# A change to a kernel

A Trainium2 kernel in raw Bass. Each change is traced through the code before it is run; then its result is given, and at the end why.

## The inputs

From the reference program:

~~~python
kernel_name = 'mk_adaln_d1_jaxref_r8_2fb051'
~~~

The reference program's inputs, by name, type and shape:

~~~text
L0_attn_x: float32 [4, 1024, 128]
L0_attn_Wq: float32 [128, 128]
L0_attn_bq: float32 [128]
L0_attn_Wk: float32 [128, 128]
L0_attn_bk: float32 [128]
L0_attn_Wv: float32 [128, 128]
L0_attn_bv: float32 [128]
L0_attn_Wo: float32 [128, 128]
L0_attn_bo: float32 [128]
L0_ffn_wqkv: float32 [2, 128, 1536]
L0_ffn_q_scale: float32 [2, 64]
L0_ffn_k_scale: float32 [2, 64]
L0_ffn_wo: float32 [2, 512, 128]
L0_ffn_ln_g: float32 [2, 128]
L0_ffn_ln_b: float32 [2, 128]
L0_ffn_w1: float32 [2, 128, 682]
L0_ffn_b1: float32 [2, 682]
L0_ffn_w2: float32 [2, 341, 128]
L0_ffn_b2: float32 [2, 128]
L0_c: float32 [4, 128]
L0_wmod: float32 [128, 768]
~~~

## The kernel

This version passes the check below. Parts that the changes do not touch are left out, as marked.

~~~python
from contextlib import ExitStack
from itertools import chain
import numpy as np
import concourse.bass as bass
from concourse import mybir
F32 = mybir.dt.float32
BF16 = mybir.dt.bfloat16
ALU = mybir.AluOpType
ACT = mybir.ActivationFunctionType
AX = mybir.AxisListType
P = 128
B, N, D = 4, 1024, 128
H, HD = 16, 8
TOK = B * N
CH = 512
NCH = TOK // CH
TPC = CH // P
TPB = N // P
GH = 4
# ... lines 20 to 23 left out
SROWS = HD * len(QROWS)
MROWS = 3
HROWS = SROWS + MROWS
HALF = P // 2
VW = 2 * HD
ATT_SCALE = float(1.0 / np.sqrt(np.float32(HD)))
EPS = 1e-5
LH, LD = 8, 64
INNER = LH * LD
WINDOW = 64
HID = 341
HCH = ((0, 128), (128, 128), (256, HID - 256))
# ... lines 36 to 41 stand in the diff
ROOT_HALF = float(np.sqrt(0.5))
NORM_SHIFT = 16
TABLE_SET = "natural_log_exp_and_others"
# ... lines 45 to 47 left out
TURNED = GH * MROWS * TPC
OUT_INC = 16
def fill_stack(sp, t, b, j):
    for w, name in enumerate(("q_stack", "k_stack")):
        for par in range(2):
# ... lines 53 to 58 left out
    for w, rows in enumerate((QROWS, KROWS)):
        for r, part in enumerate(rows):
            sp.dma_start(t["part_rows"][w, :, r, :, bass.ds(b * N, N)],
                         t["qk_parts"][:, w, part, bass.ds(b * N, N)]).then_inc(t["parts_saved"][b], 16)
def load_heads(sp, t, b):
# ... lines 64 to 66 left out
    rows = t["head_rows"].rearrange("j (h k d) n -> k (j h) d n", h=GH, k=4)
# ... lines 68 to 102 left out
def prep_phase(nc, t, dram):
    with ExitStack() as ctx:
        def sb(name, shape, dt=F32):
            return ctx.enter_context(nc.sbuf_tensor(name, shape, dt))
        def sem(name):
            return t["first_scope"].enter_context(nc.semaphore(name))
# ... lines 109 to 111 left out
        rest = sb("a_rest", [P, 2, 2, CH])
# ... lines 113 to 147 left out
        mid_ready = sem("mid_ready")
# ... lines 149 to 159 left out
        def columns(m):
            return slice(m * CH, (m + 1) * CH)
# ... lines 162 to 265 left out
                nc.vector.tensor_copy(t["x_t"][:, columns(m)], bank_x[:, :]).then_inc(x_kept, 1)
# ... lines 267 to 310 left out
            def centre(m):
                pe.wait_ge(x_kept, m + 1)
                after(pe, v_kept, m - 1)
                nc.tensor.matmul(bank_cv[m % 2][:, :], t["center"][:, :], t["x_t"][:, columns(m)],
                                 start=True, stop=True).then_inc(centred, 1)
            def variance(m):
                pe.wait_ge(squared, m + 1)
                after(pe, log_ready, m)
                nc.tensor.matmul(bank_var[:, :], t["mean"][:, :], rstd[:, m % 2], start=True, stop=True
                                 ).then_inc(var_ready, 1)
# ... lines 321 to 362 left out
def attention_phase(nc, t, dram, prepare):
    KT = N // P
# ... lines 365 to 377 left out
    with ExitStack() as ctx:
        def sb(name, shape, dt=F32):
            return ctx.enter_context(nc.sbuf_tensor(name, shape, dt))
        def sem(name):
            return t["first_scope"].enter_context(nc.semaphore(name))
# ... lines 383 to 391 left out
        ps_max = [ctx.enter_context(nc.psum_tensor(f"ps_max{i}", [P, 2, CH], F32)) for i in range(2)]
        ps_score = [ctx.enter_context(nc.psum_tensor(f"ps_score{i}", [P, CH], F32)) for i in range(BANKS)]
        ps_out = ctx.enter_context(nc.psum_tensor("ps_out", [P, CH], F32))
# ... lines 395 to 432 left out
        for c, (at, n) in enumerate(HCH):
# ... lines 434 to 557 left out
            def keep_rows(g, c, count):
                act.wait_ge(bank_ready, count)
                act.wait_ge(rows_placed[c], ROWS_INC * g + 1)
                nc.scalar.activation(max_rows[:, c, :], ps_score[TURN % BANKS][0:TURNED, 0:P // 2].bitcast(BF16),
                                     ACT.Copy).then_inc(bank_read, 1)
# ... lines 563 to 622 left out
            nc.vector.scalar_tensor_tensor(out=first_x, in0=ps_attn, scalar=t["mod"][:, 2, 0:1], in1=first_x,
                                           op0=ALU.mult, op1=ALU.add).then_inc(t["x_updated"], 1)
# ... lines 625 to 627 left out
            nc.vector.tensor_scalar(t["xa"][:, 0, 1:CH + 1], ps_in, t["mod"][:, 4, 0:1], t["mod"][:, 3, 0:1],
                                    ALU.mult, ALU.add).then_inc(t["input_ready"], 1)
# ... lines 630 to 652 left out
            def turn_rows(g, c, count=None):
                if count is not None:
                    pe.wait_ge(bank_read, count)
                pe.wait_ge(parts_ready, 2 * g + (c + 1))
                nc.tensor.transpose(ps_score[TURN % BANKS][0:TURNED, 0:P // 2].bitcast(BF16),
                                    max_parts[:, c].rearrange("p a k n -> p (a k n)"), t["identity_bf"][:, :]
                                    ).then_inc(bank_ready, 1)
# ... lines 660 to 720 left out
                            nc.tensor.matmul(ps_in, t["center"][:, :], first_x, start=True, stop=True
                                             ).then_inc(t["in_centred"], 1)
                        if final and n == FIRST_AT + 3:
                            pe.wait_ge(t["in_squared"], 1)
                            nc.tensor.matmul(ps_in_var, t["mean"][:, :], first_sq[:, :], start=True, stop=True
                                             ).then_inc(t["in_var_ready"], 1)
# ... lines 727 to 741 left out
def after(engine, sem, count):
    if not (isinstance(count, int) and count <= 0):
        engine.wait_ge(sem, count)
def transformer_phase(nc, t, out, attend):
    with ExitStack() as ctx:
        def sb(name, shape, dt=F32):
            return ctx.enter_context(nc.sbuf_tensor(name, shape, dt))
        def sem(name):
            return ctx.enter_context(nc.semaphore(f"layer_{name}"))
        wqkv, wout, w1, w2, b1, b2, ln_g, ln_b, table, masks = (t[name] for name in (
            "wqkv", "wout", "w1", "w2", "b1", "b2", "ln_g", "ln_b", "table", "masks"))
        shifted = sb("shifted", [P, 2, CH])
# ... lines 754 to 759 left out
        unit = sb("unit", [P, 2, 2 * INNER])
# ... lines 761 to 771 left out
        heads_t = sb("heads_t", [P, 4, CH])
        x_mid = sb("x_mid", [P, 2, CH + 1])
        mid_n = sb("mid_n", [P, CH])
        minus_g = sb("minus_g", [P, DEPTH])
        mid_sq = sb("mid_sq", [P, CH])
        mid_half = sb("mid_half", [P, CH])
        mid_h = sb("mid_h", [P, CH])
        hidden = sb("hidden", [P, 3, CH])
        t["den"], t["inverse"] = t["xb"][:, 1, 1:P + 1], t["xb"][:, 1, P + 1:2 * P + 1]
        in_sq, in_rstd = t["xb"][:, 3, 1:CH + 1], t["xb"][:, 3, CH + 1:N + 1]
        ps_qk = ctx.enter_context(nc.psum_tensor("ps_qk", [P, 2 * INNER], F32))
        ps_turn = ctx.enter_context(nc.psum_tensor("ps_turn", [P, 2 * INNER], F32))
        ps_sim = ctx.enter_context(nc.psum_tensor("ps_sim", [P, 2, 512], F32))
        ps_a = ctx.enter_context(nc.psum_tensor("ps_a", [P, CH], F32))
        ps_b = ctx.enter_context(nc.psum_tensor("ps_b", [P, CH], F32))
# ... lines 787 to 794 stand in the diff
        turn_done = sem("turn_done")
        sim_done = sem("sim_done")
        probs_turned = sem("probs_turned")
# ... lines 798 to 805 left out
        unit_ready = sem("unit_ready")
        rope_step = sem("rope_step")
        rotated = sem("rotated")
# ... lines 809 to 817 left out
        heads_ready = sem("heads_ready")
        heads_kept = sem("heads_kept")
        shift_ready = [sem(f"shift_ready{i}") for i in range(2)]
        out_projected = sem("out_projected")
        mid_ready = sem("mid_ready")
        mid_centred = sem("mid_centred")
        mid_squared = sem("mid_squared")
        mid_var = sem("mid_var")
        mid_logged = sem("mid_logged")
        mid_rstd_ready = sem("mid_rstd_ready")
        mid_half_ready = sem("mid_half_ready")
        mid_step = sem("mid_step")
        mid_normed = sem("mid_normed")
        mid_h_ready = sem("mid_h_ready")
        gate_done = [sem(f"gate_done{k}") for k in range(3)]
        gate_kept = [sem(f"gate_kept{k}") for k in range(3)]
        gelu_ready = sem("gelu_ready")
        linear_done = [sem(f"linear_done{k}") for k in range(3)]
        hidden_ready = [sem(f"hidden_ready{k}") for k in range(3)]
        down_done = sem("down_done")
        x_out = sem("x_out")
# ... lines 839 to 847 left out
        total_ready = sem("total_ready")
        o_turned = sem("o_turned")
        o_kept = sem("o_kept")
        stored = [sem(f"stored{i}") for i in range(2)]
        block = ctx.enter_context(nc.Block())
        def tile(s, offset):
            return s - offset if 0 <= s - offset < TILES else None
# ... lines 855 to 865 stand in the diff
            return (t["xa"], t["xb"]) if l == 0 else (t["xb"], t["xa"])
# ... lines 867 to 876 stand in the diff
            def shift(c):
                l, b, par, at = place(c)
                src = layer_buffers(l)[0]
                if l:
                    sp.wait_ge(x_out, c - (NCH - 1))
                else:
                    sp.wait_ge(input_ready, c + 1)
                after(sp, qk_done, TPC * (c - 1))
                after(sp, v_done, TPC * (c - 1))
                for lo in (0, 64):
                    first = par * CH + (lo == 0)
# ... lines 888 to 900 left out
            for s in SLOTS:
# ... lines 902 to 904 left out
                    mix_values(tile(s, 16))
                if s == 21:
# ... lines 907 to 918 stand in the diff
                if n % TPC == 0:
                    c = n // TPC
                    pe.wait_ge(shift_ready[c % 2], 32 * (c // 2 + 1))
                after(pe, k_kept, n - 1)
                if n < 2:
                    after(pe, heads_kept, n - 4)
                    after(pe, probs_kept, n - 3)
                    after(pe, v_kept, n)
                nc.tensor.matmul(ps_v, own_rows(n), wqkv[:, n // LAYER, 2 * INNER:], start=True, stop=True
                                 ).then_inc(v_done, 1)
            def project_qk(n):
# ... lines 930 to 933 left out
                for w in range(2):
                    mm = nc.tensor.matmul(ps_qk[:, w * INNER:(w + 1) * INNER], own_rows(n),
                                          wqkv[:, n // LAYER, w * INNER:(w + 1) * INNER], start=True, stop=True)
                mm.then_inc(qk_done, 1)
            def turn_qk(n):
# ... lines 939 to 946 left out
                for k in range(8):
                    mm = nc.tensor.transpose(ps_turn[:, k * P:(k + 1) * P], turned[:, n % 2, k * P:(k + 1) * P],
                                             t["identity"][:, :])
                mm.then_inc(turn_done, 1)
            def similarity(n):
# ... lines 952 to 957 left out
                for win in range(2):
                    for bank in range(2):
                        at = slice(64 * bank, 64 * bank + 64)
# ... lines 961 to 964 left out
                for h in range(LH):
                    at = slice(64 * (h % 2), 64 * (h % 2) + 64)
                    for win in range(2):
                        first = P * i + WINDOW * win
                        mm = nc.tensor.matmul(ps_sim[64 * win:64 * win + 64, h % 2, (h // 2) * P:(h // 2 + 1) * P],
# ... lines 970 to 973 left out
            def turn_probs(n):
# ... lines 975 to 982 left out
                for h in range(LH):
                    mm = nc.tensor.transpose(ps_turn[:, h * P:(h + 1) * P], probs[:, n % 2, h, :],
                                             t["identity"][:, :])
                mm.then_inc(probs_turned, 1)
            def weigh_values(n):
# ... lines 988 to 994 left out
                for h in range(LH):
# ... lines 996 to 998 left out
                    mm = nc.tensor.matmul(out[64:P], probs_t[:, n % 2, h, 64:P], v_aug[:, i, h, :],
                                          start=True, stop=True)
                mm.then_inc(values_done, 1)
            def turn_heads(n):
                pe.wait_ge(heads_ready, n + 1)
                after(pe, probs_kept, min(n + 2, TILES))
                if n >= TILES - 1:
                    after(pe, heads_kept, n)
                    after(pe, k_kept, min(n + 3, TILES))
                    after(pe, v_kept, min(n + 5, TILES))
                for k in range(4):
                    mm = nc.tensor.transpose(ps_o[:, k * P:(k + 1) * P], heads[:, n % 2, k * P:(k + 1) * P],
                                             t["identity"][:, :])
# ... lines 1012 to 1019 stand in the diff
                    after(pe, in_squared, min(c + 4, NCH))
                    after(pe, input_ready, min(c + 4, NCH))
                    after(pe, gate_kept[1], c)
# ... lines 1023 to 1071 stand in the diff
                pe.wait_ge(mid_h_ready, c + 1)
                after(pe, gate_kept[0], c + 1)
                if c < 4:
                    after(pe, x_out, c)
                    after(pe, x_updated, min(c + 5, NCH))
# ... lines 1077 to 1105 stand in the diff
                pe.wait_ge(t["context_ready"], c // 2 + 1)
                after(pe, gate_kept[0], c - 3)
                if c < 4:
                    after(pe, x_out, c - 4)
                    after(pe, x_updated, c)
                    after(pe, hidden_ready[1], c - 4)
                    after(pe, hidden_ready[2], c - 4)
                    after(pe, mid_normed, c - 3)
                nc.tensor.matmul(ps_attn, t["wo"][:, :], t["xa"][:, c // 2, 1 + (c % 2) * CH:1 + (c % 2 + 1) * CH],
# ... lines 1115 to 1126 left out
                nc.tensor.matmul(ps_in, t["center"][:, :], t["x_t"][:, c * CH:(c + 1) * CH], start=True, stop=True
                                 ).then_inc(in_centred, 1)
            def variance_in(c):
                pe.wait_ge(in_squared, c + 1)
                after(pe, probs_kept, TPC * c - 7)
                if c < 2:
                    after(pe, in_logged, c)
                    after(pe, q_kept, TPC * c - 6)
                nc.tensor.matmul(ps_in_var, t["mean"][:, :], in_sq[:, :], start=True, stop=True
                                 ).then_inc(in_var_ready, 1)
            attend["pe"](pe)
            pe.wait_ge(input_ready, 1)
            pe.wait_ge(t["out_kept"], 2 * NG * B + 1)
            pe.wait_ge(cleared, 8)
# ... lines 1141 to 1162 stand in the diff
                    similarity(tile(s, 1))
                if tile(s, 2) is not None:
# ... lines 1165 to 1186 stand in the diff
                act.wait_ge(v_done, n + 1)
                after(act, values_done, n + 2 - V_RING)
                nc.scalar.activation(v_aug[:, n % V_RING, :, 0:LD], ps_v.rearrange("p (h d) -> p h d", h=LH),
                                     ACT.Copy).then_inc(v_kept, 1)
            def square_qk(n):
                act.wait_ge(qk_done, n + 1)
                after(act, normed_in, n)
                nc.scalar.activation(squares[:, :], ps_qk[:, :], ACT.Square).then_inc(squared, 1)
            def invert_norms(n):
                act.wait_ge(clipped_ready, n + 1)
                nc.scalar.activation(log_norm[:, n % 2, :], clipped[:, n % 2, :], ACT.Ln,
                                     scale=float(2 ** NORM_SHIFT)).then_inc(log_ready, 1)
                act.wait_ge(log_ready, n + 1)
                after(act, unit_ready, n - 1)
                nc.scalar.activation(inv_norm[:, n % 2, :], log_norm[:, n % 2, :], ACT.Exp, scale=-0.5,
                                     bias=norm_bias[:, :]).then_inc(inv_norm_ready, 1)
# ... lines 1203 to 1213 left out
            def exponentials(n):
                act.wait_ge(sim_shifted, n + 1)
                flat = probs[:, n % 2].rearrange("p h k -> p (h k)")
                nc.scalar.activation(flat, flat, ACT.Exp, scale=QK_SCALE).then_inc(exp_ready, 1)
            def keep_probs(n):
                act.wait_ge(probs_turned, n + 1)
                after(act, values_done, n - 1)
                nc.scalar.activation(probs_t[:, n % 2].rearrange("p h k -> p (h k)"), ps_turn[:, :], ACT.Copy
                                     ).then_inc(probs_kept, 1)
            def keep_heads(n):
# ... lines 1224 to 1226 left out
                        act.wait_ge(t["out_placed"][c], OUT_INC * NG * B + 1)
                after(act, out_projected, n // TPC)
                nc.scalar.activation(heads_t[:, :, (n % TPC) * P:(n % TPC + 1) * P],
# ... lines 1230 to 1258 stand in the diff
            def gelu(c):
# ... lines 1260 to 1275 stand in the diff
                nc.scalar.activation(in_sq[:, :], ps_in, ACT.Square).then_inc(in_squared, 1)
            def root_in(c):
                act.wait_ge(in_var_ready, c + 1)
                after(act, in_scaled, c)
                nc.scalar.activation(in_rstd[:, :], ps_in_var, ACT.Ln, bias=t["eps_col"][:, :]).then_inc(in_logged, 1)
                act.wait_ge(in_logged, c + 1)
                nc.scalar.activation(in_rstd[:, :], in_rstd[:, :], ACT.Exp, scale=-0.5).then_inc(in_rstd_ready, 1)
            attend["act"](act)
            act.wait_ge(cleared, 8)
# ... lines 1285 to 1330 stand in the diff
                dve.wait_ge(squared, n + 1)
                nc.vector.tensor_reduce(norms[:, n % 2, :], squares[:, :].rearrange("p (h d) -> p h d", d=LD),
                                        AX.X, ALU.add).then_inc(normed_in, 1)
# ... lines 1334 to 1338 left out
            def newton(n):
                dve.wait_ge(inv_norm_ready, n + 1)
                guess, step = inv_norm[:, n % 2, :], norms[:, n % 2, :]
                nc.vector.scalar_tensor_tensor(out=step, in0=guess, scalar=-0.5, in1=guess,
                                               op0=ALU.mult, op1=ALU.mult).then_inc(norm_step, 1)
                dve.wait_ge(norm_step, 3 * n + 1)
                nc.vector.tensor_tensor(step, step, clipped[:, n % 2, :], ALU.mult).then_inc(norm_step, 1)
# ... lines 1346 to 1373 left out
            def divide_heads(n):
                dve.wait_ge(inv_sum_ready, n + 1)
                after(dve, heads_turned, n - 1)
                nc.vector.tensor_tensor(heads[:, n % 2, :].rearrange("p (a h d) -> p a h d", a=2, d=LD),
                                        outs[:, :, :, 0:LD], share(n).broadcast_to((P, 2, 4, LD)), ALU.mult
                                        ).then_inc(heads_ready, 1)
# ... lines 1380 to 1427 stand in the diff
                dve.wait_ge(attn_projected, c + 1)
                nc.vector.scalar_tensor_tensor(out=x, in0=ps_attn, scalar=t["mod"][:, 2, b:b + 1], in1=x,
                                               op0=ALU.mult, op1=ALU.add).then_inc(x_updated, 1)
            def modulate_in(c):
                b, at = c // 2, 1 + (c % 2) * CH
                dve.wait_ge(in_rstd_ready, c + 1)
                nc.vector.tensor_tensor(ps_in, ps_in, in_rstd[:, :], ALU.mult).then_inc(in_scaled, 1)
                dve.wait_ge(in_scaled, c + 1)
                nc.vector.tensor_scalar(t["xa"][:, b, at:at + CH], ps_in, t["mod"][:, 4, b:b + 1],
                                        t["mod"][:, 3, b:b + 1], ALU.mult, ALU.add).then_inc(input_ready, 1)
            attend["dve"](dve)
            dve.wait_ge(t["out_kept"], 2 * NG * B + 1)
            nc.vector.tensor_scalar(minus_g[:, :], ln_g[:, :], -1.0, None, ALU.mult).then_inc(cleared, 1)
            nc.vector.memset(v_mix[0:64, 0, :, 0:LD], 0.0).then_inc(cleared, 1)
            nc.vector.memset(k_t[:, :, 0:WINDOW], 0.0).then_inc(cleared, 1)
            nc.vector.memset(norm_bias[:, :], float(0.5 * NORM_SHIFT * np.log(2.0))).then_inc(cleared, 1)
            nc.vector.memset(t["xb"][:, :, 0:1], 0.0).then_inc(cleared, 1)
            nc.vector.memset(x_mid[:, 0, 0:1], 0.0).then_inc(cleared, 1)
# ... lines 1446 to 1468 stand in the diff
                    invert_sums(tile(s, 3))
                if early(s, -5) is not None:
                    modulate_in(early(s, -5))
                if tile(s, 3) is not None:
# ... lines 1473 to 1486 stand in the diff
                i, l = n % TPB, n // LAYER
                x = unit[:, n % 2, :].rearrange("p (w h d) -> p w h d", w=2, d=LD)
                cos, sin = (table[:, l, part, i].rearrange("p w (a d) -> p w a d", a=1) for part in range(2))
                a_out = turned[:, n % 2, :].rearrange("p (w h d) -> p w h d", w=2, d=LD)
                b_out = turn_sin[:, :].rearrange("p (w h d) -> p w h d", w=2, d=LD)
                pool.wait_ge(unit_ready, n + 1)
                after(pool, turn_done, n - 1)
                nc.gpsimd.tensor_tensor(a_out, x, cos.broadcast_to((P, 2, LH, LD)), ALU.mult).then_inc(rope_step, 1)
                after(pool, rotated, n)
                for half in range(2):
                    d, e = half * LD // 2, (1 - half) * LD // 2
                    nc.gpsimd.tensor_tensor(b_out[:, :, :, d:d + LD // 2], x[:, :, :, e:e + LD // 2],
                                            sin[:, :, :, d:d + LD // 2].broadcast_to((P, 2, LH, LD // 2)),
                                            ALU.mult).then_inc(rope_step, 1)
                pool.wait_ge(rope_step, 3 * n + 3)
                nc.gpsimd.tensor_tensor(turned[:, n % 2, :], turned[:, n % 2, :], turn_sin[:, :], ALU.add
                                        ).then_inc(rotated, 1)
# ... lines 1504 to 1510 left out
def build(nc, dram, out):
    with ExitStack() as whole:
# ... lines 1513 to 1517 left out
        sb("center", [P, P])
        sb("mean", [P, P])
        sb("eps_col", [P, 1])
        sb("c_t", [P, B])
        sb("mod", [P, 6, B])
# ... lines 1523 to 1526 left out
        sb("x_t", [P, TOK])
        sb("wqkv", [D, DEPTH, 3 * INNER])
        sb("wout", [P, DEPTH, INNER // P, D])
        sb("w1", [D, DEPTH, 2 * HID])
        sb("w2", [P, DEPTH, 3, D])
        sb("b1", [P, DEPTH, 2, 3])
        sb("b2", [P, DEPTH])
# ... lines 1534 to 1538 left out
        sb("xa", [P, B, N + 1])
# ... lines 1540 to 1547 left out
        t["head_rows"] = nc.dram_tensor("head_rows", (NG, P, TOK), F32, kind="Internal").ap()
# ... lines 1549 to 1579 left out
    half = np.arange(0, LD, 2, dtype=np.float32)
# ... lines 1581 to 1585 left out
    scale = np.tile(base[None, :] ** power[:, None], (1, 2))
# ... lines 1587 to 1593 left out
    own, before = np.where(b <= a, 0.0, -1e30), np.where(b >= a, 0.0, -1e30)
# ... lines 1595 to 1613 left out
~~~

## The check

Each version is built for the chip and then run in the instruction-level simulator with its race detector on. The run must end, and the outputs must be finite and agree with the reference within bounds. A version can fail by a data race, a semaphore race, a deadlock, NaN or inf, wrong values, a read of memory that it has not written, or a refusal by the build. The simulator fills memory that was never written with NaN and refuses most reads of bytes that still belong to an earlier tile.

## Change 1, to the kernel above

~~~diff
--- before.py
+++ after.py
@@ -36,6 +36,7 @@
 DEPTH = 2
 TILES = DEPTH * B * TPB
 CHUNKS = DEPTH * NCH
+PIECES = CHUNKS + 1
 LAYER = TILES // DEPTH
 V_RING = 5
 QK_SCALE = 8.0
@@ -787,8 +788,26 @@
         ps_t0, ps_t1 = ps_turn[:, 0:INNER], ps_turn[:, INNER:]
         ps_o, ps_v = ps_t1, ps_t1
         ps_attn, ps_in, ps_in_var = ps_a[:, :], ps_b[:, :], ps_t0
-        ps_out, ps_cen, ps_var, ps_down = ps_b[:, :], ps_b[:, :], ps_a[:, :], ps_a[:, :]
-        ps_gate, ps_linear = (ps_a[:, :], ps_b[:, :], ps_b[:, :]), (ps_b[:, :], ps_a[:, :], ps_a[:, :])
+        last_h = shifted[:, 0, 0:CH // 2]
+        last_hidden = unit[:, 1, 0:3 * (CH // 2)].rearrange("p (k n) -> p k n", k=3)
+        def bank_a(p):
+            lo, hi = columns(p)
+            return ps_qk[:, 0:CH // 2] if aside(p) else ps_a[:, lo:hi]
+        def bank_b(p):
+            lo, hi = columns(p)
+            return ps_qk[:, INNER:INNER + CH // 2] if aside(p) else ps_b[:, lo:hi]
+        def gate_bank(p, k):
+            return bank_b(p) if k else bank_a(p)
+        def linear_bank(p, k):
+            return bank_a(p) if k else bank_b(p)
+        def own(buffer, p):
+            lo, hi = columns(p)
+            return buffer[:, lo:hi]
+        def norm_input(p):
+            return last_h if aside(p) else own(mid_h, p)
+        def hidden_part(p, width, k):
+            lo, hi = columns(p)
+            return last_hidden[0:width, k] if aside(p) else hidden[0:width, k, lo:hi]
         cleared = sem("f_cleared")
         qk_done = sem("qk_done")
         v_done = sem("v_done")
@@ -855,11 +874,25 @@
         def chunk(s, offset):
             c, late = divmod(s - offset, TPC)
             return c if late == 0 and 0 <= c < CHUNKS else None
+        def piece(s, offset):
+            if s - offset == TPC * (CHUNKS - 1) - TPC // 2:
+                return CHUNKS - 1
+            c = chunk(s, offset)
+            return c + 1 if c == CHUNKS - 1 else c
+        def columns(p):
+            return (0 if p < CHUNKS else CH // 2), (CH // 2 if p == CHUNKS - 1 else CH)
+        def rows_of(r):
+            lo, hi = columns(r + NCH)
+            return min(r, NCH - 1), lo, hi
+        def aside(p):
+            return p == CHUNKS - 1
+        def prior(p):
+            return min(p, CHUNKS - 1)
         def early(s, offset):
             c, late = divmod(s - offset, TPC)
             return c if late == 0 and 0 < c < NCH else None
         def place(c):
-            l, rest = divmod(c, NCH)
+            l, rest = divmod(min(c, CHUNKS - 1), NCH)
             b, par = divmod(rest, 2)
             return l, b, par, 1 + par * CH
         def layer_buffers(l):
@@ -867,10 +900,10 @@
         def own_rows(n):
             return shifted[:, (n // TPC) % 2, (n % TPC) * P:(n % TPC + 1) * P]
         SLOTS = range(-38, TILES + 16)
-        DRAIN = min(NCH, 16 - 2)
+        ROWS = NCH + 1
         totals = squares[:, :].rearrange("p (i n) -> p i n", i=2)
         rows = unit[:, 0, :].rearrange("p (i n) -> p i n", i=2)
-        ps_rows = ps_qk[:, :].rearrange("p (i n) -> p i n", i=2)
+        ps_rows = ps_sim
         out_v = out.rearrange("b (t p) d -> p (b t) d", p=P)
         @block.sync
         def _(sp):
@@ -907,12 +940,13 @@
                     save_inverse(sp, t, B - 1)
                 if s == 23:
                     spread_inverse(sp, t, B - 1)
-            for m in range(NCH):
-                sp.wait_ge(o_kept, m + 1)
-                sp.dma_start(out_v[:, m * TPC:(m + 1) * TPC, :], rows[:, m % 2].rearrange("p (t d) -> p t d", d=D)
-                             ).then_inc(stored[m % 2], 16)
-            for i in range(2):
-                sp.wait_ge(stored[i], 16 * (NCH // 2))
+            for r in range(ROWS):
+                m, lo, hi = rows_of(r)
+                sp.wait_ge(o_kept, r + 1)
+                sp.dma_start(out_v[:, m * TPC + lo // P:m * TPC + hi // P, :],
+                             rows[:, m % 2, lo:hi].rearrange("p (t d) -> p t d", d=D)).then_inc(stored[m % 2], 16)
+            sp.wait_ge(stored[0], 16 * (NCH // 2))
+            sp.wait_ge(stored[1], 16 * (NCH // 2) + 16)
         @block.tensor
         def _(pe):
             def project_v(n):
@@ -1012,8 +1046,12 @@
                 mm.then_inc(heads_turned, 1)
             def project_out(c):
                 l = place(c)[0]
-                pe.wait_ge(heads_kept, TPC * c + TPC)
-                after(pe, hidden_ready[0], c)
+                lo, hi = columns(c)
+                pe.wait_ge(heads_kept, min(TPC * c + TPC, TILES) if not aside(c) else TPC * c + TPC // 2)
+                if aside(c):
+                    pe.wait_ge(unit_ready, TILES)
+                else:
+                    after(pe, hidden_ready[0], prior(c))
                 if c < 5:
                     after(pe, mid_squared, c)
                     after(pe, mid_normed, c)
@@ -1023,49 +1061,50 @@
                     after(pe, gate_kept[2], c)
                     after(pe, mid_ready, c)
                 for k in range(4):
-                    mm = nc.tensor.matmul(ps_out, wout[:, l, k, :], heads_t[:, k, :],
+                    mm = nc.tensor.matmul(bank_b(c), wout[:, l, k, :], heads_t[:, k, lo:hi],
                                           start=(k == 0), stop=(k == 3))
                 mm.then_inc(out_projected, 1)
             def centre(c):
+                lo, hi = columns(c)
                 pe.wait_ge(mid_ready, c + 1)
-                after(pe, mid_ready, c + 1)
-                nc.tensor.matmul(ps_cen, t["center"][:, :], x_mid[:, c % 2, 0:CH], start=True, stop=True
+                nc.tensor.matmul(bank_b(c), t["center"][:, :], x_mid[:, place(c)[2], lo:hi], start=True, stop=True
                                  ).then_inc(mid_centred, 1)
             def variance(c):
                 pe.wait_ge(mid_squared, c + 1)
-                after(pe, x_out, c)
+                if not aside(c):
+                    after(pe, x_out, prior(c))
                 if c < 1:
                     after(pe, x_updated, min(c + 4, NCH))
                     after(pe, gate_kept[0], c)
                     after(pe, hidden_ready[1], c)
                     after(pe, hidden_ready[2], c)
                     after(pe, mid_normed, c)
-                nc.tensor.matmul(ps_var, t["mean"][:, :], mid_sq[:, :], start=True, stop=True
+                nc.tensor.matmul(bank_a(c), t["mean"][:, :], own(mid_sq, c), start=True, stop=True
                                  ).then_inc(mid_var, 1)
             def gate0(c):
                 at, width = HCH[0]
                 pe.wait_ge(mid_h_ready, c + 1)
                 after(pe, mid_normed, c + 1)
-                nc.tensor.matmul(ps_gate[0][0:width, :], w1[:, place(c)[0], HID + at:HID + at + width], mid_h[:, :],
-                                 start=True, stop=True).then_inc(gate_done[0], 1)
+                nc.tensor.matmul(gate_bank(c, 0)[0:width, :], w1[:, place(c)[0], HID + at:HID + at + width],
+                                 norm_input(c), start=True, stop=True).then_inc(gate_done[0], 1)
             def gate1(c):
                 at, width = HCH[1]
                 pe.wait_ge(mid_h_ready, c + 1)
                 after(pe, mid_squared, c + 1)
                 after(pe, mid_normed, c + 1)
-                nc.tensor.matmul(ps_gate[1][0:width, :], w1[:, place(c)[0], HID + at:HID + at + width], mid_h[:, :],
-                                 start=True, stop=True).then_inc(gate_done[1], 1)
+                nc.tensor.matmul(gate_bank(c, 1)[0:width, :], w1[:, place(c)[0], HID + at:HID + at + width],
+                                 norm_input(c), start=True, stop=True).then_inc(gate_done[1], 1)
             def gate2(c):
                 at, width = HCH[2]
                 pe.wait_ge(mid_h_ready, c + 1)
                 after(pe, gate_kept[1], c + 1)
-                nc.tensor.matmul(ps_gate[2][0:width, :], w1[:, place(c)[0], HID + at:HID + at + width], mid_h[:, :],
-                                 start=True, stop=True).then_inc(gate_done[2], 1)
+                nc.tensor.matmul(gate_bank(c, 2)[0:width, :], w1[:, place(c)[0], HID + at:HID + at + width],
+                                 norm_input(c), start=True, stop=True).then_inc(gate_done[2], 1)
             def linear0(c):
                 at, width = HCH[0]
                 pe.wait_ge(mid_h_ready, c + 1)
                 after(pe, gate_kept[2], c + 1)
-                nc.tensor.matmul(ps_linear[0][0:width, :], w1[:, place(c)[0], at:at + width], mid_h[:, :],
+                nc.tensor.matmul(linear_bank(c, 0)[0:width, :], w1[:, place(c)[0], at:at + width], norm_input(c),
                                  start=True, stop=True).then_inc(linear_done[0], 1)
             def linear1(c):
                 at, width = HCH[1]
@@ -1077,29 +1116,29 @@
                     after(pe, hidden_ready[1], c)
                     after(pe, hidden_ready[2], c)
                     after(pe, mid_normed, c + 1)
-                nc.tensor.matmul(ps_linear[1][0:width, :], w1[:, place(c)[0], at:at + width], mid_h[:, :],
+                nc.tensor.matmul(linear_bank(c, 1)[0:width, :], w1[:, place(c)[0], at:at + width], norm_input(c),
                                  start=True, stop=True).then_inc(linear_done[1], 1)
             def linear2(c):
                 at, width = HCH[2]
                 pe.wait_ge(mid_h_ready, c + 1)
                 after(pe, hidden_ready[1], c + 1)
-                nc.tensor.matmul(ps_linear[2][0:width, :], w1[:, place(c)[0], at:at + width], mid_h[:, :],
+                nc.tensor.matmul(linear_bank(c, 2)[0:width, :], w1[:, place(c)[0], at:at + width], norm_input(c),
                                  start=True, stop=True).then_inc(linear_done[2], 1)
             def project_down(c):
                 for k in range(3):
                     pe.wait_ge(hidden_ready[k], c + 1)
-                after(pe, hidden_ready[2], c + 1)
                 for k, (at, width) in enumerate(HCH):
-                    mm = nc.tensor.matmul(ps_down, w2[0:width, place(c)[0], k, :], hidden[0:width, k, :],
+                    mm = nc.tensor.matmul(bank_a(c), w2[0:width, place(c)[0], k, :], hidden_part(c, width, k),
                                           start=(k == 0), stop=(k == 2))
                 mm.then_inc(down_done, 1)
-            def turn_rows(m):
-                pe.wait_ge(total_ready, m + 1)
-                if m == 0:
-                    pe.wait_ge(unit_ready, TILES)
+            def turn_rows(r):
+                m, lo, hi = rows_of(r)
+                pe.wait_ge(total_ready, r + 1)
+                if r == 0:
+                    pe.wait_ge(heads_ready, TILES)
                 after(pe, o_kept, m - 1)
-                for k in range(TPC):
-                    mm = nc.tensor.transpose(ps_rows[:, m % 2, k * P:(k + 1) * P], totals[:, m % 2, k * P:(k + 1) * P],
+                for k in range(lo, hi, P):
+                    mm = nc.tensor.transpose(ps_rows[:, m % 2, k:k + P], totals[:, m % 2, k:k + P],
                                              t["identity"][:, :])
                 mm.then_inc(o_turned, 1)
             def project_attention(c):
@@ -1141,22 +1180,22 @@
             for s in SLOTS:
                 if tile(s, 3) is not None:
                     weigh_values(tile(s, 3))
-                if chunk(s, 11) is not None:
-                    project_down(chunk(s, 11))
+                if piece(s, 11) is not None:
+                    project_down(piece(s, 11))
                 if tile(s, 1) is not None:
                     turn_qk(tile(s, 1))
                 if early(s, -6) is not None:
                     centre_in(early(s, -6))
-                if chunk(s, 8) is not None:
-                    variance(chunk(s, 8))
+                if piece(s, 8) is not None:
+                    variance(piece(s, 8))
                 if early(s, -7) is not None:
                     project_attention(early(s, -7))
-                if chunk(s, 7) is not None:
-                    project_out(chunk(s, 7))
-                if chunk(s, 9) is not None:
-                    gate2(chunk(s, 9))
-                if chunk(s, 10) is not None:
-                    linear2(chunk(s, 10))
+                if piece(s, 7) is not None:
+                    project_out(piece(s, 7))
+                if piece(s, 9) is not None:
+                    gate2(piece(s, 9))
+                if piece(s, 10) is not None:
+                    linear2(piece(s, 10))
                 if tile(s, -1) is not None:
                     project_v(tile(s, -1))
                 if tile(s, 1) is not None:
@@ -1165,22 +1204,20 @@
                     turn_probs(tile(s, 2))
                 if tile(s, -1) is not None:
                     project_qk(tile(s, -1))
-                if chunk(s, 9) is not None:
-                    linear1(chunk(s, 9))
-                    linear0(chunk(s, 9))
+                if piece(s, 9) is not None:
+                    linear1(piece(s, 9))
+                    linear0(piece(s, 9))
                 if tile(s, 3) is not None:
                     turn_heads(tile(s, 3))
                 if early(s, -6) is not None:
                     variance_in(early(s, -6))
-                if chunk(s, 7) is not None:
-                    centre(chunk(s, 7))
-                if chunk(s, 8) is not None:
-                    gate1(chunk(s, 8))
-                    gate0(chunk(s, 8))
-                if s >= TILES + 2 and (s - TILES - 2) < DRAIN:
-                    turn_rows(s - TILES - 2)
-            for m in range(DRAIN, NCH):
-                turn_rows(m)
+                if piece(s, 7) is not None:
+                    centre(piece(s, 7))
+                if piece(s, 8) is not None:
+                    gate1(piece(s, 8))
+                    gate0(piece(s, 8))
+                if TILES + 3 <= s < TILES + 3 + ROWS:
+                    turn_rows(s - TILES - 3)
         @block.scalar
         def _(act):
             def keep_v(n):
@@ -1230,29 +1267,36 @@
                                      ps_o.rearrange("p (k n) -> p k n", k=4), ACT.Copy).then_inc(heads_kept, 1)
             def square_mid(c):
                 act.wait_ge(mid_centred, c + 1)
-                after(act, mid_normed, c)
-                nc.scalar.activation(mid_sq[:, :], ps_cen, ACT.Square).then_inc(mid_squared, 1)
+                after(act, mid_normed, prior(c))
+                nc.scalar.activation(own(mid_sq, c), bank_b(c), ACT.Square).then_inc(mid_squared, 1)
             def root_mid(c):
+                sq = own(mid_sq, c)
                 act.wait_ge(mid_var, c + 1)
-                nc.scalar.activation(mid_sq[:, :], ps_var, ACT.Ln, bias=t["eps_col"][:, :]
-                                     ).then_inc(mid_logged, 1)
+                nc.scalar.activation(sq, bank_a(c), ACT.Ln, bias=t["eps_col"][:, :]).then_inc(mid_logged, 1)
                 act.wait_ge(mid_logged, c + 1)
-                nc.scalar.activation(mid_sq[:, :], mid_sq[:, :], ACT.Exp, scale=-0.5).then_inc(mid_rstd_ready, 1)
+                nc.scalar.activation(sq, sq, ACT.Exp, scale=-0.5).then_inc(mid_rstd_ready, 1)
                 act.wait_ge(mid_rstd_ready, c + 1)
-                nc.scalar.activation(mid_half[:, :], mid_sq[:, :], ACT.Square, scale=ROOT_HALF).then_inc(mid_half_ready, 1)
+                nc.scalar.activation(own(mid_half, c), sq, ACT.Square, scale=ROOT_HALF).then_inc(mid_half_ready, 1)
             def scale_mid(c):
                 l = place(c)[0]
                 act.wait_ge(mid_normed, c + 1)
-                for k in range(3):
-                    after(act, gate_done[k], c)
-                    after(act, linear_done[k], c)
-                nc.scalar.activation(mid_h[:, :], mid_n[:, :], ACT.Identity, scale=minus_g[:, l:l + 1],
+                if aside(c):
+                    act.wait_ge(qk_done, TILES)
+                    act.wait_ge(v_done, TILES)
+                else:
+                    for k in range(3):
+                        after(act, gate_done[k], prior(c))
+                        after(act, linear_done[k], prior(c))
+                nc.scalar.activation(norm_input(c), own(mid_n, c), ACT.Identity, scale=minus_g[:, l:l + 1],
                                      bias=ln_b[:, l:l + 1]).then_inc(mid_h_ready, 1)
             def keep_gate(c, k):
                 l, (at, width) = place(c)[0], HCH[k]
                 act.wait_ge(gate_done[k], c + 1)
-                after(act, down_done, c)
-                nc.scalar.activation(hidden[0:width, k], ps_gate[k][0:width, :], ACT.Identity,
+                if aside(c):
+                    act.wait_ge(rotated, TILES)
+                else:
+                    after(act, down_done, prior(c))
+                nc.scalar.activation(hidden_part(c, width, k), gate_bank(c, k)[0:width, :], ACT.Identity,
                                      bias=b1[0:width, l, 1, k:k + 1]).then_inc(gate_kept[k], 1)
             def load_gelu(c):
                 nc.scalar.preload_act_table_set(GELU_SET)
@@ -1260,16 +1304,20 @@
                 width = HCH[2][1]
                 for k in range(3):
                     act.wait_ge(gate_kept[k], c + 1)
-                nc.scalar.activation(hidden[:, 0:2, :], hidden[:, 0:2, :], ACT.Gelu).then_inc(gelu_ready, 1)
-                nc.scalar.activation(hidden[0:width, 2, :], hidden[0:width, 2, :], ACT.Gelu).then_inc(gelu_ready, 1)
+                lo, hi = columns(c)
+                full = last_hidden[:, 0:2] if aside(c) else hidden[:, 0:2, lo:hi]
+                rest = hidden_part(c, width, 2)
+                nc.scalar.activation(full, full, ACT.Gelu).then_inc(gelu_ready, 1)
+                nc.scalar.activation(rest, rest, ACT.Gelu).then_inc(gelu_ready, 1)
             def load_exp(c):
                 nc.scalar.preload_act_table_set(TABLE_SET)
-            def keep_rows(m):
-                act.wait_ge(o_turned, m + 1)
-                if m == 0:
+            def keep_rows(r):
+                m, lo, hi = rows_of(r)
+                act.wait_ge(o_turned, r + 1)
+                if r == 0:
                     act.wait_ge(rotated, TILES)
                 after(act, stored[m % 2], 16 * (m // 2))
-                nc.scalar.activation(rows[:, m % 2], ps_rows[:, m % 2], ACT.Copy).then_inc(o_kept, 1)
+                nc.scalar.activation(rows[:, m % 2, lo:hi], ps_rows[:, m % 2, lo:hi], ACT.Copy).then_inc(o_kept, 1)
             def square_in(c):
                 act.wait_ge(in_centred, c + 1)
                 after(act, in_var_ready, c)
@@ -1285,46 +1333,44 @@
             for s in SLOTS:
                 if tile(s, 3) is not None:
                     keep_heads(tile(s, 3))
-                if chunk(s, 7) is not None:
-                    square_mid(chunk(s, 7))
-                if chunk(s, 8) is not None:
-                    keep_gate(chunk(s, 8), 1)
+                if piece(s, 7) is not None:
+                    square_mid(piece(s, 7))
+                if piece(s, 8) is not None:
+                    keep_gate(piece(s, 8), 1)
                 if early(s, -6) is not None:
                     root_in(early(s, -6))
                 if tile(s, 1) is not None:
                     exponentials(tile(s, 1))
-                if chunk(s, 8) is not None:
-                    keep_gate(chunk(s, 8), 0)
+                if piece(s, 8) is not None:
+                    keep_gate(piece(s, 8), 0)
                 if tile(s, -1) is not None:
                     invert_norms(tile(s, -1))
                 if tile(s, 0) is not None:
                     keep_k(tile(s, 0))
                     keep_q(tile(s, 0))
-                if chunk(s, 8) is not None:
-                    load_gelu(chunk(s, 8))
-                if chunk(s, 7) is not None:
-                    root_mid(chunk(s, 7))
+                if piece(s, 8) is not None:
+                    load_gelu(piece(s, 8))
+                if piece(s, 7) is not None:
+                    root_mid(piece(s, 7))
                 if tile(s, -2) is not None:
                     keep_v(tile(s, -2))
                 if early(s, -7) is not None:
                     square_in(early(s, -7))
-                if chunk(s, 8) is not None:
-                    keep_gate(chunk(s, 8), 2)
-                    gelu(chunk(s, 8))
+                if piece(s, 8) is not None:
+                    keep_gate(piece(s, 8), 2)
+                    gelu(piece(s, 8))
                 if tile(s, 1) is not None:
                     keep_probs(tile(s, 1))
-                if chunk(s, 7) is not None:
-                    scale_mid(chunk(s, 7))
+                if piece(s, 7) is not None:
+                    scale_mid(piece(s, 7))
                 if tile(s, -2) is not None:
                     square_qk(tile(s, -2))
-                if chunk(s, 8) is not None:
-                    load_exp(chunk(s, 8))
+                if piece(s, 8) is not None:
+                    load_exp(piece(s, 8))
                 if s == 0:
                     guess_inverse(nc, act, t, B - 1)
-                if s >= TILES + 2 and (s - TILES - 2) < DRAIN:
+                if TILES + 2 <= s < TILES + 2 + ROWS:
                     keep_rows(s - TILES - 2)
-            for m in range(DRAIN, NCH):
-                keep_rows(m)
         @block.vector
         def _(dve):
             def sum_norms(n):
@@ -1380,48 +1426,56 @@
             def add_out(c):
                 l, b, par, at = place(c)
                 x_in = layer_buffers(l)[0]
+                lo, hi = columns(c)
+                total = bank_b(c)
                 dve.wait_ge(out_projected, c + 1)
-                nc.vector.tensor_tensor(x_mid[0:64, par, 0:CH], ps_out[0:64, :], x_in[0:64, b, at:at + CH], ALU.add)
-                nc.vector.tensor_tensor(x_mid[64:P, par, 1:CH + 1], ps_out[64:P, :], x_in[64:P, b, at:at + CH],
-                                        ALU.add).then_inc(mid_ready, 1)
+                nc.vector.tensor_tensor(x_mid[0:64, par, lo:hi], total[0:64, :], x_in[0:64, b, at + lo:at + hi], ALU.add)
+                nc.vector.tensor_tensor(x_mid[64:P, par, lo + 1:hi + 1], total[64:P, :],
+                                        x_in[64:P, b, at + lo:at + hi], ALU.add).then_inc(mid_ready, 1)
                 if par == 0:
                     dve.wait_ge(mid_ready, c + 1)
                     nc.vector.tensor_copy(x_mid[64:P, 1, 0:1], x_mid[64:P, 0, CH:CH + 1])
             def norm_mid(c):
+                var, normed = bank_a(c), own(mid_n, c)
                 dve.wait_ge(mid_half_ready, c + 1)
-                nc.vector.scalar_tensor_tensor(out=ps_var, in0=ps_var, scalar=EPS, in1=mid_half[:, :],
+                nc.vector.scalar_tensor_tensor(out=var, in0=var, scalar=EPS, in1=own(mid_half, c),
                                                op0=ALU.add, op1=ALU.mult).then_inc(mid_step, 1)
                 dve.wait_ge(mid_step, 2 * c + 1)
-                after(dve, mid_h_ready, c)
-                nc.vector.scalar_tensor_tensor(out=mid_n[:, :], in0=ps_var, scalar=1.5, in1=mid_sq[:, :],
+                after(dve, mid_h_ready, prior(c))
+                nc.vector.scalar_tensor_tensor(out=normed, in0=var, scalar=1.5, in1=own(mid_sq, c),
                                                op0=ALU.subtract, op1=ALU.mult).then_inc(mid_step, 1)
                 dve.wait_ge(mid_step, 2 * c + 2)
-                nc.vector.tensor_tensor(mid_n[:, :], ps_cen, mid_n[:, :], ALU.mult).then_inc(mid_normed, 1)
+                nc.vector.tensor_tensor(normed, bank_b(c), normed, ALU.mult).then_inc(mid_normed, 1)
             def gated_hidden(c, k):
                 l, (at, width) = place(c)[0], HCH[k]
+                part = hidden_part(c, width, k)
                 dve.wait_ge(linear_done[k], c + 1)
                 dve.wait_ge(gelu_ready, 2 * c + 2)
-                nc.vector.scalar_tensor_tensor(out=hidden[0:width, k, :], in0=ps_linear[k][0:width, :],
-                                               scalar=b1[0:width, l, 0, k:k + 1], in1=hidden[0:width, k, :],
+                nc.vector.scalar_tensor_tensor(out=part, in0=linear_bank(c, k)[0:width, :],
+                                               scalar=b1[0:width, l, 0, k:k + 1], in1=part,
                                                op0=ALU.add, op1=ALU.mult).then_inc(hidden_ready[k], 1)
             def add_down(c):
                 l, b, par, at = place(c)
                 x_res = layer_buffers(l)[1]
+                lo, hi = columns(c)
                 dve.wait_ge(down_done, c + 1)
-                for lo, first in ((0, 0), (64, 1)):
+                for half, first in ((0, 0), (64, 1)):
                     op = nc.vector.scalar_tensor_tensor(
-                        out=x_res[lo:lo + 64, b, at:at + CH], in0=ps_down[lo:lo + 64, :],
-                        scalar=b2[lo:lo + 64, l:l + 1], in1=x_mid[lo:lo + 64, par, first:first + CH],
+                        out=x_res[half:half + 64, b, at + lo:at + hi], in0=bank_a(c)[half:half + 64, :],
+                        scalar=b2[half:half + 64, l:l + 1], in1=x_mid[half:half + 64, par, first + lo:first + hi],
                         op0=ALU.add, op1=ALU.add)
                 op.then_inc(x_out, 1)
-            def add_gated(m):
+            def add_gated(r):
+                m, lo, hi = rows_of(r)
                 b, i = divmod(m, 2)
-                dve.wait_ge(x_out, NCH + m + 1)
-                if m == 0:
+                dve.wait_ge(x_out, NCH + r + 1)
+                if r == 0:
                     dve.wait_ge(normed_in, TILES)
                 after(dve, o_turned, m - 1)
-                nc.vector.scalar_tensor_tensor(out=totals[:, i], in0=t["xa"][:, b, 1 + i * CH:1 + (i + 1) * CH],
-                                               scalar=t["mod"][:, 5, b:b + 1], in1=t["x_t"][:, m * CH:(m + 1) * CH],
+                nc.vector.scalar_tensor_tensor(out=totals[:, i, lo:hi],
+                                               in0=t["xa"][:, b, 1 + i * CH + lo:1 + i * CH + hi],
+                                               scalar=t["mod"][:, 5, b:b + 1],
+                                               in1=t["x_t"][:, m * CH + lo:m * CH + hi],
                                                op0=ALU.mult, op1=ALU.add).then_inc(total_ready, 1)
             def add_attention(c):
                 b, x = c // 2, t["x_t"][:, c * CH:(c + 1) * CH]
@@ -1446,23 +1500,23 @@
             nc.vector.memset(v_mix[:, :, :, LD:LD + 1], 1.0).then_inc(cleared, 1)
             nc.vector.memset(v_aug[:, :, :, LD:LD + 1], 1.0).then_inc(cleared, 1)
             for s in SLOTS:
-                if chunk(s, 9) is not None:
-                    norm_mid(chunk(s, 9))
+                if piece(s, 9) is not None:
+                    norm_mid(piece(s, 9))
                 if early(s, -6) is not None:
                     add_attention(early(s, -6))
-                if chunk(s, 8) is not None:
-                    add_out(chunk(s, 8))
+                if piece(s, 8) is not None:
+                    add_out(piece(s, 8))
                 if tile(s, 2) is not None:
                     top_sims(tile(s, 2))
                     shift_sims(tile(s, 2))
-                if chunk(s, 10) is not None:
-                    gated_hidden(chunk(s, 10), 1)
-                if chunk(s, 11) is not None:
-                    gated_hidden(chunk(s, 11), 2)
+                if piece(s, 10) is not None:
+                    gated_hidden(piece(s, 10), 1)
+                if piece(s, 11) is not None:
+                    gated_hidden(piece(s, 11), 2)
                 if tile(s, 0) is not None:
                     sum_norms(tile(s, 0))
-                if chunk(s, 10) is not None:
-                    gated_hidden(chunk(s, 10), 0)
+                if piece(s, 10) is not None:
+                    gated_hidden(piece(s, 10), 0)
                 if tile(s, 0) is not None:
                     clip_norms(tile(s, 0))
                 if tile(s, 3) is not None:
@@ -1473,14 +1527,12 @@
                     divide_heads(tile(s, 3))
                 if tile(s, 0) is not None:
                     newton(tile(s, 0))
-                if chunk(s, 11) is not None:
-                    add_down(chunk(s, 11))
+                if piece(s, 11) is not None:
+                    add_down(piece(s, 11))
                 if tile(s, 0) is not None:
                     unit_qk(tile(s, 0))
-                if s >= TILES + 1 and (s - TILES - 1) < DRAIN:
+                if TILES + 1 <= s < TILES + 1 + ROWS:
                     add_gated(s - TILES - 1)
-            for m in range(DRAIN, NCH):
-                add_gated(m)
         @block.gpsimd
         def _(pool):
             def rope(n):
~~~

### Trace

1. The diff in order.
   - `PIECES` is added.
   - Bank and buffer helpers are added: `bank_a`/`bank_b` (ps_a/ps_b, or ps_qk for piece 15), `last_h` in `shifted`, `last_hidden` in `unit[:, 1]`.
   - `piece`, `columns`, `rows_of`, `aside` and `prior` are added, and `place` clamps.
   - `DRAIN` goes, `ROWS` is 9, and `ps_rows` moves from ps_qk to ps_sim.
   - The store loop runs over 9 pieces, with final waits on `stored`.
   - PE: every chunk function takes a piece, and `turn_rows` waits `heads_ready` and starts at `TILES + 3`.
   - ACT: the same for square, root, scale, gate and gelu, and `keep_rows` starts at `TILES + 2`.
   - DVE: the same for add_out, norm_mid, gated_hidden and add_down, and `add_gated` starts at `TILES + 1`.

2. Numbers. TILES = 2*4*8 = 64, NCH = 8, CHUNKS = 16, TPC = 4. `piece` returns 14 at s-offset 56, 15 at 58 (4*15-2) and 16 at 60. Columns are (0,512) for 14, (0,256) for 15 and (256,512) for 16. `rows_of(7)` is (7, 0, 256) and `rows_of(8)` is (7, 256, 512). The halves tile the chunk exactly.

3. Does piece 15 overwrite live ps_qk? `project_out(15)` waits `unit_ready` 64. `unit_qk(63)` comes after the squares and norms of that tile, so the printed readers of ps_qk are finished. Inside the piece, gate0 waits `mid_normed`, gate2 waits `gate_kept[1]`, linear0 waits `gate_kept[2]`, linear1 waits `gate_kept[0]`, linear2 waits `hidden_ready[1]`, and `project_down` waits all three `hidden_ready`. Each rewrite of a bank follows its reader.

4. Do pieces 14 and 16 clash in ps_a and ps_b? `project_out(16)` waits `hidden_ready[0]` >= prior(16) = 15, the last read of ps_b by piece 14. `variance(16)` waits `x_out` >= 15, the last read of ps_a by piece 14. Closed.

5. Scratch buffers. `square_mid(15)` and `square_mid(16)` wait `mid_normed` 15, so mid_sq and mid_half are free of piece 14, and 15 and 16 use disjoint columns. `norm_mid` waits `mid_h_ready` 15. `scale_mid(15)` writes `shifted[:, 0, 0:256]` after `qk_done` and `v_done` 64, the last PE reads. `scale_mid(16)` waits gate and linear counts of 15. `keep_gate(15)` writes `unit[:, 1, 0:768]` after `rotated` 64, when rope(63) has read it; 768 fits in 1024. `keep_gate(16)` waits `down_done` 15.

6. x_mid. Piece 15 writes columns 0:256 on partitions 0-63 and 1:257 on 64-127; piece 16 writes 256:512 and 257:513. centre(16) reads column 256 on the upper half, which piece 15 wrote. Column 0 there comes from the par == 0 copy after piece 14. Values agree, and operands are float32 vector, scalar and matmul forms already in use.

7. Final counts. `add_gated(8)` needs `x_out` 8+8+1 = 17, and pieces 0 to 16 give 17. `stored[1]` receives rows m = 1, 3, 5, 7, 7, that is 80 = 16*4+16. `stored[0]` receives 64. Both match.

8. ps_rows in ps_sim: `turn_rows(0)` waits `heads_ready` 64. The lines that name the PSUM tensor behind `outs` are left out, but `divide_heads` is its last printed reader, and shift_sims(63) feeds it through the probabilities.

9. Does the interleaving of slots still progress? PE slot 65 runs project_out(15) (`heads_kept` 62, given by slot 64), gate2(14), linear1/0(14), turn_heads(62) and centre(15). centre(15) waits `mid_ready` 16, from add_out(15) in DVE slot 66. DVE slot 65 holds norm_mid(14), tile 63's similarities, divide_heads(62) and add_gated(0). None of these needs PE work after centre(15). DVE slot 66 begins with add_out(15), so this one moves.

10. PE slot 66: weigh_values(63), variance(15), linear2(14), turn_heads(63), gate1/gate0(15). gate1(15) needs `mid_h_ready` 16, from ACT slot 65, which needs norm_mid(15) at the head of DVE slot 67. DVE slot 66 ends with add_gated(1), whose `o_turned` count is 0 and is skipped by `after`. This also moves.

11. PE slot 67: project_down(14), project_out(16), gate2(15), linear1/0(15), then centre(piece(67, 7)). Here s-offset is 60, so `chunk` gives 15 and `piece` gives 16. centre(16) executes `pe.wait_ge(mid_ready, c + 1)`, so `mid_ready` >= 17. Only afterwards, in the same slot, comes `turn_rows(s - TILES - 3)` = turn_rows(0), the first increment of `o_turned`.

12. Who gives the 17th `mid_ready`? Only `add_out` increments it, once per piece, so it is add_out(16), issued at piece(s, 8) with s = 68 on DVE.

13. Does DVE reach slot 68? DVE slot 67 is norm_mid(15), gated_hidden(14, 2), add_down(14), then `add_gated(s - TILES - 1)` = add_gated(2). In it m = 2, and `after(dve, o_turned, m - 1)` is a real wait for `o_turned` >= 1. The VectorE queue is strict FIFO, as the Trainium skill's TensorE page states, so add_out(16) cannot pass it.

14. The ring is therefore: DVE add_gated(2) waits for turn_rows(0); PE turn_rows(0) stands behind centre(16); centre(16) waits for add_out(16); add_out(16) stands behind add_gated(2). Could the PE reorder help? That page limits the TensorE reordering to weight loads, with matmuls in program order, and the blocking item is a queued semaphore wait. It does not open the ring.

15. Check against the old placement: turn_rows(0) was at s = TILES+2 = 66, before centre(15) of slot 67, so `o_turned` 1 was available to add_gated(2). The move to `TILES + 3` removes that margin, while centre of the last piece stays at slot 67. The difference is resolved and the ring is real in the new order.

16. Weighing: the buffer reuse and counts close wherever printed. The ring of steps 11 to 14 uses only fixed program order and counts, so every schedule meets it. The forecast is that DVE and PE stop in slot 67 and the run never ends.

Verdict before the run: it deadlocks (chance of passing: 3 in 100).

### Result

The version deadlocked.

~~~text
DeadlockException: Deadlock detected!
simulate(): machine quiescent with 12 timeline(s) still parked — deadlock:
  Core 0: PE waits for DVE, DVE waits for PE.
  Core 0: PE is stuck at I-12846 (Matmult, kernel.py:1070): layer_mid_ready (Sem206) is 16 and must be >= 17. DVE I-20952 (TensorTensor, kernel.py:1433) would add 1, but comes 2 instructions after I-20949, where DVE is stuck.
  Core 0: DVE is stuck at I-20949 (TensorScalarPtr, kernel.py:1475): layer_o_turned (Sem232) is 0 and must be >= 1. PE I-12852 (Matmult, kernel.py:1141) would add 1, but comes 5 instructions after I-12846, where PE is stuck; 8 more instructions would add to it.
  Core 0: SP is stuck at I-888 (DMACopy, kernel.py:946): layer_o_kept (Sem233) is 0 and must be >= 1. ACT I-17740 (Activation, kernel.py:1320) would add 1, but comes 1 instruction after I-17739, where ACT is stuck; 8 more instructions would add to it.
  Core 0: ACT is stuck at I-17739 (EventSemaphore, just before kernel.py:1320): layer_o_turned (Sem232) is 0 and must be >= 1. PE I-12852 (Matmult, kernel.py:1141) would add 1, but comes 5 instructions after I-12846, where PE is stuck; 8 more instruction
~~~

## Trying a fix

Step 14 names the ring: PE at 1070 needs `layer_mid_ready` 17, DVE at 1475 needs `layer_o_turned` 1. The move of `turn_rows` to `TILES + 3` closed it. A repair must issue `turn_rows(0)` before `centre(16)`; `TILES + 2` does, and keeps the `heads_ready` wait.

~~~diff
--- before.py
+++ after.py
@@ -1217,6 +1217,6 @@
                     gate1(piece(s, 8))
                     gate0(piece(s, 8))
-                if TILES + 3 <= s < TILES + 3 + ROWS:
-                    turn_rows(s - TILES - 3)
+                if TILES + 2 <= s < TILES + 2 + ROWS:
+                    turn_rows(s - TILES - 2)
         @block.scalar
         def _(act):
~~~

In PE slot 66, `turn_rows(0)` needs `total_ready` 1 from DVE slot 65 and `heads_ready` 64, which `turn_heads(63)` already awaits. `add_gated(2)` then passes and `add_out(16)` feeds `centre(16)`. `turn_rows(1)` ends PE slot 67, so `add_gated(3)` also passes before `norm_mid(16)`, which the gates of PE slot 68 await. All nine rows fit. The risk is a hidden race: in left-out readers of `ps_sim`, or between rows 7 and 8 in one bank. Chance of passing: 83 in 100.

The patched version failed with a data race.

~~~text
PsumBankConflict: PSUM bank conflict (core 0): Activation READ(ps_sim) and the earlier PE WRITE(ps_sim) both use PSUM bank 5, partitions 0-31, and nothing orders them: the earlier instruction is PE instruction #8318 and engine Activation is only synchronized with PE instructions through #8316. Two engines may not access one 2048-byte PSUM bank within the same 32-partition quadrant at the same time, reads included and whether or not their bytes overlap (here partitions 0-127 on PE and 0-127 on Activation): the bank is one single-ported RAM per partition and the hardware does not arbitrate. On trn2 the NEFF runs to completion and NRT reports TRAINIUM_NC_ERROR_TYPE_PSUM_COLLISION (NRT_EXEC_COMPLETED_WITH_ERR, code 1004), a colliding read can return corrupted data and a colliding Activation or DVE write is mostly dropped; measured for every pairing of a PE write, an Activation read or write and a DVE read or write in one block, clean across quadrants and across banks. Order the two with a semaphore wait, or put them on different banks. (neuron-cc's scheduler fences such pairs, in a pass 
~~~

### A second try, on top of the first

The deadlock is gone and a fault it hid shows. The cut message says Activation reads `ps_sim` bank 5, ordered only through PE #8316, while PE #8318 writes that bank. `rows_of` gives rows 7 and 8 both m = 7, so both use `ps_rows[:, 1]`, and each has two transposes. This likely makes #8315 and #8316 `turn_rows(7)` and #8317 and #8318 `turn_rows(8)`. `keep_rows(7)` waits `o_turned` 8; `turn_rows(8)` waits `o_kept` only m - 1 = 6, which covers `keep_rows(5)` but not `keep_rows(7)`. The columns are disjoint, the bank is not. Splitting the last row set this off. `turn_rows(8)` must wait for `o_kept` 8; rows 0 to 7 already wait for their bank's last reader. `totals` and `rows` lie in SBUF, so their disjoint halves need no such wait.

~~~diff
--- before.py
+++ after.py
@@ -1137,5 +1137,5 @@
                 if r == 0:
                     pe.wait_ge(heads_ready, TILES)
-                after(pe, o_kept, m - 1)
+                after(pe, o_kept, r if r == NCH else m - 1)
                 for k in range(lo, hi, P):
                     mm = nc.tensor.transpose(ps_rows[:, m % 2, k:k + P], totals[:, m % 2, k:k + P],
~~~

`turn_rows(8)` now follows `keep_rows(7)`, the bank's only other reader in flight, and `keep_rows(8)` still follows `turn_rows(8)` through `o_turned` 9. No ring forms: `keep_rows(7)` needs `o_turned` 8, issued before the new wait, and `stored[1]` 48 from earlier stores. The store of row 7 may raise `stored[1]` while `keep_rows(8)` waits for 48, but that store follows `keep_rows(7)`, which waited for the same 48. Little remains unrun, apart from final values. Chance of passing: 91 in 100.

The patched version passed the check.

The runs confirm that the first patch opens the ring and that the second orders rows 7 and 8 in their bank (not run on a chip). The two patches together cure both faults. It gives up the later start of `turn_rows` and the overlap of `turn_rows(8)` with `keep_rows(7)`. For rows 0 and 1, "already wait for their bank's last reader" guesses at the left-out lines behind `outs`. The first try's "must issue `turn_rows(0)` before `centre(16)`" is too strict: starting `add_gated` at `TILES + 2` would put `add_gated(2)` behind `add_out(16)` and open this ring as well.

## Why change 1 failed

The rule comes from the code's issue order and the first message: a blocked wait holds back everything behind it on its engine. The Trainium skill's TensorE page adds that VectorE is strict FIFO and that matmuls keep program order, so a chip would hang too (not run). In the kernel before change 1, `turn_rows(0)` stood in slot 66, ahead of the last `centre` in slot 67.

The second fault has its own rule: two engines may not use one PSUM bank in the same 32-partition quadrant at once, even at disjoint columns. The skill's PSUM page and the second message both give it. Before the change, each m was one whole row in one bank, so `after(pe, o_kept, m - 1)` covered the last reader.

The trace in hindsight. Steps 11 to 14 decided the result, and their slot numbers recount correctly.

Step 16 is false in "the buffer reuse and counts close wherever printed". For row 8 the `o_kept` count was short of the bank's last reader, as the second run showed.

Steps 3 and 8 rested partly on left-out lines, `unit_qk` and the tensor behind `outs`. The first result settled the ring only; the patched version passed with both reuses in place.

To carry over. When a stage moves to another slot of a schedule, list each engine's order in the overlapping slots and follow every cross-engine wait back to its producer. When a piece is split and its halves share a PSUM bank and quadrant, check that a wait orders the write of one half against another engine's read of the other.
